# A change to a kernel

A Trainium2 kernel in raw Bass. Each change is traced through the code before it is run; then its result is given, and at the end why.

## The inputs

From the reference program:

~~~python
kernel_name = 'mk_seq_postln_d2_jaxref_r8_af72a7'
~~~

The reference program's inputs, by name, type and shape:

~~~text
L0_attn_x: float32 [2, 1024, 256]
L0_attn_Wq: float32 [256, 256]
L0_attn_bq: float32 [256]
L0_attn_Wk: float32 [256, 64]
L0_attn_bk: float32 [64]
L0_attn_Wv: float32 [256, 64]
L0_attn_bv: float32 [64]
L0_attn_Wo: float32 [256, 256]
L0_attn_bo: float32 [256]
L0_attn_alpha: float32 [16]
L0_ffn_weight: float32 [256, 256]
L0_ffn_bias: float32 [256]
L1_attn_Wq: float32 [256, 256]
L1_attn_bq: float32 [256]
L1_attn_Wk: float32 [256, 256]
L1_attn_bk: float32 [256]
L1_attn_Wv: float32 [256, 256]
L1_attn_bv: float32 [256]
L1_attn_Wo: float32 [256, 256]
L1_attn_bo: float32 [256]
L1_ffn_gate_w: float32 [8, 256]
L1_ffn_wg: float32 [8, 256, 128]
L1_ffn_wu: float32 [8, 256, 128]
L1_ffn_wd: float32 [8, 128, 256]
L1_ffn_sg: float32 [256, 256]
L1_ffn_su: float32 [256, 256]
L1_ffn_sd: float32 [256, 256]
~~~

## The kernel

This version passes the check below. Parts that the changes do not touch are left out, as marked.

~~~python
from contextlib import ExitStack
import numpy as np
import concourse.bass as bass
from concourse import mybir
F32 = mybir.dt.float32
BF16 = mybir.dt.bfloat16
I32 = mybir.dt.int32
U32 = mybir.dt.uint32
ACT = mybir.ActivationFunctionType
ALU = mybir.AluOpType
AX = mybir.AxisListType
P = 128
# ... lines 13 to 17 left out
CH = CT * P
NT = NB * TPB
NC = NT // CT
HEADS = 16
HD = 16
GH = 4
NG = HEADS // GH
# ... lines 25 to 29 left out
TILES = {0: 3, 1: 4}
# ... lines 31 to 38 left out
NY = HEADS + NG
# ... lines 40 to 51 left out
def build(nc, a, out):
    ctx = ExitStack()
    with ctx:
# ... lines 55 to 58 left out
        ps = ctx.enter_context(nc.psum_tensor("ps", [P, 8, 512], F32))
        ident = sb("ident", [P, P])
        identb = sb("identb", [P, P], BF16)
        none = sb("none", [1, CH], BF16)
# ... lines 63 to 69 left out
        raw = sb("raw", [P, CH])
        vstat = sb("vstat", [P, 2, TPB, GH, 32])
        probs = sb("probs", [P, PRING, GH, CH])
        den = sb("den", [P, CH])
        rsum = sb("rsum", [P, 2, CH // 32, 2])
# ... lines 75 to 83 left out
        alpha = sb("alpha", [P, NY])
# ... lines 85 to 138 left out
        ynT = probs_mem[0:3 * NY, 4608:5120].bitcast(BF16).rearrange("p (b n) -> p b n", b=2)
        ysp = probs_mem[:, 5120:5360].bitcast(BF16).rearrange("p (b t n) -> p b t n", b=2, t=CT)
        spread = probs_mem[0:3 * NY, 5376:5568].bitcast(BF16).rearrange("p (t n) -> p t n", t=TILES[0])
# ... lines 142 to 173 left out
        def xT_copy(m):
            return (xT0[:, :, m * CH:(m + 1) * CH], xT_in[:, :, m * CH:(m + 1) * CH])
        loads = {
            "qkv": [(w0qkv, a["w0qkv"].rearrange("(k p) n -> p k n", p=P)), (b_qk[0][:, :], a["b_qk0"]),
                    (none[:, :], a["zeros"][0:1, 0:CH])],
            "x0": [xT_copy(0)],
            "w4": [(w4raw, a["w4"].rearrange("(k p) n -> p k n", p=P)), (identb[:, :], a["identb"])],
            "head": [(hsum[:, :], a["hsum"]), (b_v[:, :], a["b_v0"].to_broadcast([P, NG * HD])),
                     (alpha[:, :], a["alpha"].to_broadcast([P, NY])), (spread, a["spread"])],
# ... lines 183 to 198 left out
        def loaded(eng, group):
            eng.wait_ge(s_load[group], 16 * len(loads[group]))
# ... lines 201 to 393 left out
                def col(n, m=0):
                    return small[:, 5, 16 * m + 4 * n:16 * m + 4 * n + 4]
                def wide(s):
                    return s.rearrange("p (t o) -> p t o", o=1).to_broadcast([P, CT, EXPERTS])
                dve.wait_ge(self.s_soft, FIRST + m + 1)
                k.then(vec.tensor_reduce(col(1), v(2), AX.X, ALU.add))
                k.then(vec.reciprocal(col(1), col(1)))
                k.then(vec.tensor_tensor(v(0), v(2), wide(col(1)), ALU.mult))
                alone(dve)
                for t in range(CT):
                    last = vec.max(small[:, 3, 8 * t:8 * t + 8], small[:, 0, 8 * t:8 * t + 8])
                k.then(last)
                alone(dve)
                idx = small[:, 4, 0:32].bitcast(U32)
                for t in range(CT):
                    last = vec.max_index(idx[:, 8 * t:8 * t + 8], small[:, 3, 8 * t:8 * t + 8],
                                         small[:, 0, 8 * t:8 * t + 8])
                k.then(last)
                top = v(3)
                i4 = idx.rearrange("p (t e) -> p t e", t=CT)
                vec.tensor_copy(small[:, 5, 32:40].rearrange("p (t m) -> p t m", t=CT), i4[:, :, 0:2])
                k.then(vec.tensor_tensor(col(2), top[:, :, 0], top[:, :, 1], ALU.add))
                pick = small[:, 5, 32:40].rearrange("p (t m) -> p t m", t=CT)
                io = iota8[:, None, :].to_broadcast([P, CT, EXPERTS])
                k.then(vec.reciprocal(col(2), col(2)))
                vec.tensor_tensor(col(0, 1), top[:, :, 0], col(2), ALU.mult)
                vec.tensor_tensor(col(1, 1), top[:, :, 1], col(2), ALU.mult)
                vec.tensor_tensor(v(0), io, pick[:, :, 0:1].to_broadcast([P, CT, EXPERTS]), ALU.is_equal)
                k.then(vec.tensor_tensor(v(1), io, pick[:, :, 1:2].to_broadcast([P, CT, EXPERTS]),
                                         ALU.is_equal))
                vec.tensor_tensor(v(0), v(0), wide(col(0, 1)), ALU.mult)
                k.then(vec.tensor_tensor(v(1), v(1), wide(col(1, 1)), ALU.mult))
                k.then(vec.tensor_tensor(v(0), v(0), v(1), ALU.add))
                k.then(vec.tensor_copy(cws[:, :, 0:8], v(0)))
                k.then(vec.tensor_tensor(v(1), v(0), cws[:, :, 0:8], ALU.subtract))
                k.then(vec.tensor_copy(cws[:, :, 8:16], v(1)))
                vec.tensor_tensor(cws[:, :, 16:24], v(1), cws[:, :, 8:16], ALU.subtract).then_inc(self.s_cws, 1)
                assert k.n + 1 == GATE_COUNT, k.n
            def first_turn(self, pe, kk):
                pe.wait_ge(self.s_xs, FIRST + 1)
                if kk == 1:
                    pe.wait_ge(self.s_half_xT, 1)
                for t in range(CT):
                    last = nc.tensor.transpose(ps[:, 7, t * P:(t + 1) * P], xs[:, t, kk * P:(kk + 1) * P], ident[:, :])
                last.then_inc(self.s_half_turned, 1)
            def first_logits(self, pe):
                pe.wait_ge(self.s_half_xT, 2)
                self.logits(pe, 0, 7)
            def first_x(self, dve, s_norm):
                dve.wait_ge(s_norm, FIRST + 1)
                nc.vector.tensor_copy(xs, x_of(0)).then_inc(self.s_xs, 1)
                nc.vector.memset(cws[:, :, 24:32], 0.0).then_inc(self.s_unused, 1)
            def first_xT(self, dve):
                for kk in range(2):
                    dve.wait_ge(self.s_half_turned, kk + 1)
                    nc.vector.tensor_copy(xT[:, kk, :], ps[:, 7, :]).then_inc(self.s_half_xT, 1)
                dve.sem_inc(self.s_xt_ps, 1)
                dve.wait_ge(self.s_half_xT, 2)
                dve.sem_inc(self.s_xT, 1)
                dve.wait_ge(self.s_unused, 1)
                self.shift(dve, 0, 7)
        s_parts = [sem(f"s_parts{layer}") for layer in range(2)]
        s_v, s_bo = sem("s_v1"), sem("s_bo")
        YN_COUNT, YN_HALF = 18, 11
        s_longest, s_flag = ([sem(f"{name}{layer}") for layer in range(2)] for name in ("s_longest", "s_flag"))
        def decide(dve):
            nc.vector.tensor_reduce(guard[:, 0:1], alpha[:, 0:HEADS], AX.X, ALU.max, apply_absolute_value=True
                                    ).then_inc(s_longest[0], 1)
            dve.wait_ge(s_longest[0], 1)
            nc.vector.tensor_scalar(flag[:, :], guard[:, 0:1], BOUND, None, ALU.is_gt).then_inc(s_flag[0], 1)
        def head():
            NTL = TILES[0]
            NU = NTL * NC
            s_w4, s_yn = loop_sem("s_w4"), loop_sem("s_yn")
            s_w4q, s_w4t, s_w4k = sem("s_w4q"), sem("s_w4t"), sem("s_w4k")
            s_a, s_a_read, s_rot, s_kept, s_sq = sem("s_a0"), sem("s_a_read"), sem("s_rot0"), sem("s_kept"), sem("s_sq0")
            s_n2, s_n2_read = sem("s_n2"), sem("s_n2_read")
            s_ysp, s_ynt, s_ynk = sem("s_ysp"), sem("s_ynt"), sem("s_ynk")
            s_bc, s_qn = sem("s_bc"), sem("s_qn")
            s_hi, s_rest, s_mid = sem("s_hi0"), sem("s_rest0"), sem("s_mid0")
# ... lines 474 to 480 stand in the diff
                return u // NTL, u % NTL
            def part(u, term):
# ... lines 483 to 488 stand in the diff
                return ops_mem[:, o:o + 512]
            @on("tensor")
            def _(pe):
                def room(m, n):
                    if AT[m, n] >= 2:
                        pe.wait_ge(s_a_read, AT[m, n] - 1)
                def projected(u):
                    m, n = unit(u)
                    room(m, n)
                    for kk in range(2):
                        last = nc.tensor.matmul(ps[:, A + AT[m, n] % 2, :], w0qkv[:, kk, n * P:(n + 1) * P],
                                                xT0[:, kk, m * CH:(m + 1) * CH], start=kk == 0, stop=kk == 1)
                    last.then_inc(s_a, 1)
                def values(m):
                    room(m, NTL)
                    for t in range(CT):
                        for kk in range(2):
                            last = nc.tensor.matmul(ps[:, A + AT[m, NTL] % 2, t * 64:(t + 1) * 64],
                                                    xT0[:, kk, m * CH + t * P:m * CH + (t + 1) * P],
                                                    w0qkv[:, kk, 3 * P:3 * P + 64], start=kk == 0, stop=kk == 1)
                    last.then_inc(s_a, 1)
                def begin(u):
                    if u >= 2:
                        pe.wait_ge(s_sq, u - 1)
                    nc.tensor.matmul(ps[:, R + u % 2, :], none[:, 0:P], none[:, :], start=True, stop=False
                                     ).then_inc(s_begun, 1)
                def rotate(u):
                    pe.wait_ge(s_a_read, AT[unit(u)] + 1)
                    nc.tensor.matmul(ps[:, R + u % 2, :], perm[:, :], u_sin[:, u % 2, :], start=False, stop=True
                                     ).then_inc(s_rot, 1)
                def lengths(u):
                    m, n = unit(u)
# ... lines 521 to 528 stand in the diff
                                                sq0[:, u % 8, t * P:(t + 1) * P],
                                                hsum[:, 0:8] if n < 2 else hsum[:, 8:12], start=True, stop=True)
# ... lines 531 to 545 stand in the diff
                                     ).then_inc(s_bc, 1)
                loaded(pe, "qkv")
                for u in range(NU + LATER + 2):
                    if u < NU:
                        if u % NTL == 0:
# ... lines 551 to 556 stand in the diff
                        spread_factors(u - LATER)
                    if 0 <= u - 1 < NU:
# ... lines 559 to 568 stand in the diff
                        values(2)
                        values(3)
                    if u == 3:
                        pe.wait_ge(s_w4q, 1)
                        pt = ps[:, S, 0:256].bitcast(BF16)
                        for kk in range(2):
                            for r in range(2):
                                last = nc.tensor.transpose(pt[:, kk * C + r * P:kk * C + (r + 1) * P],
                                                           w4a[:, r, kk * P:(kk + 1) * P], identb[:, :])
                        last.then_inc(s_w4t, 1)
                loaded(pe, "late")
            @on("scalar")
            def _(act):
                def keep(u):
                    act.wait_ge(s_rot, u + 1)
                    nc.scalar.copy(rot(u), ps[:, R + u % 2, :]).then_inc(s_kept, 1)
                    if u >= 8:
                        act.wait_ge(s_n2, u - 7)
                    nc.scalar.activation(sq0[:, u % 8, :], ps[:, R + u % 2, :], ACT.Square).then_inc(s_sq, 1)
                def keep_hi(u):
                    act.wait_ge(s_qn, u + 1)
                    nc.scalar.copy(part(u, 0), ps[:, S + u % 3, :]).then_inc(s_hi, 1)
                def keep_mid(u):
                    act.wait_ge(s_rest, u + 1)
                    nc.scalar.copy(part(u, 1), rest[:, u % 2, :]).then_inc(s_mid, 1)
                for u in range(NU + LATER + 2):
                    if 0 <= u - LATER < NU and (u - LATER) % NTL == 0:
                        m = (u - LATER) // NTL
# ... lines 597 to 603 stand in the diff
                        keep_hi(u - LATER)
                    if 0 <= u - LATER - 1 < NU:
                        keep_mid(u - LATER - 1)
                loaded(act, "late")
            @on("gpsimd")
            def _(pool):
                nc.gpsimd.memset(vstat[:, 0, :, :, HD:32], 1.0)
                nc.gpsimd.memset(vstat[:, 1, :, :, 0:HD], 1.0)
                nc.gpsimd.memset(rsum[:, :, :, :], 0.0)
                for u in range(NU):
                    pool.wait_ge(s_mid, u + 1)
                    nc.gpsimd.tensor_tensor(part(u, 2), rest[:, u % 2, :], part(u, 1), ALU.subtract).then_inc(s_lo, 1)
            @on("vector")
            def _(dve):
                vec = nc.vector
                def turned(u):
                    m, n = unit(u)
                    dve.wait_ge(s_a, AT[m, n] + 1)
                    dve.wait_ge(s_begun, u + 1)
                    for o, r in ((ps[:, R + u % 2, :], 0), (u_sin[:, u % 2, :], 1)):
                        last = vec.scalar_tensor_tensor(out=o, in0=ps[:, A + AT[m, n] % 2, :],
                                                        scalar=b_qk[0][:, n:n + 1],
                                                        in1=rope[:, r, m % 2 * CH:(m % 2 + 1) * CH],
                                                        op0=ALU.add, op1=ALU.mult)
                    last.then_inc(s_a_read, 1)
                def normalised(u):
                    dve.wait_ge(s_bc, u + 1)
                    dve.wait_ge(s_kept, u + 1)
                    vec.tensor_tensor(ps[:, S + u % 3, :], ps[:, S + u % 3, :], rot(u), ALU.mult).then_inc(s_qn, 1)
                def less_hi(u):
                    dve.wait_ge(s_hi, u + 1)
                    if u >= 2:
                        dve.wait_ge(s_lo, u - 1)
                    vec.tensor_tensor(rest[:, u % 2, :], ps[:, S + u % 3, :], part(u, 0), ALU.subtract
                                      ).then_inc(s_rest, 1)
                def values(m):
                    dve.wait_ge(s_a, AT[m, NTL] + 1)
                    dst = vres[:, m // 2 * NG:(m // 2 + 1) * NG, m % 2 * CT:(m % 2 + 1) * CT, 0:HD]
                    bias = b_v[:, :].rearrange("p (g n) -> p g n", g=NG)
                    bank = A + AT[m, NTL] % 2
                    for t in range(CT):
                        last = vec.tensor_tensor(dst[:, :, t, :],
                                                 ps[:, bank, t * 64:(t + 1) * 64].rearrange("p (g n) -> p g n", g=NG),
                                                 bias, ALU.add)
                    last.then_inc(s_a_read, 1)
                def factors(m, half):
                    f, y, t, r = (small[:, n, 0:CT * NY] for n in range(4))
                    y3 = y.rearrange("p (t n) -> p t n", t=CT)
                    r3 = r.rearrange("p (t n) -> p t n", t=CT)
                    if half == 0:
                        k = Count(dve, s_yn, m * YN_COUNT)
                        dve.wait_ge(s_n2, NTL * (m + 1))
                        alone(dve)
                        k.then(vec.tensor_scalar(f, ps[:, N, 0:CT * NY], 1e-30, None, ALU.max))
                        dve.sem_inc(s_n2_read, 1)
                        rsqrt(k, y, f, t)
                        assert k.n == YN_HALF, k.n
                        return
                    k = Count(dve, s_yn, m * YN_COUNT + YN_HALF)
                    k.then(vec.tensor_tensor(f, f, y, ALU.mult))
                    k.then(vec.tensor_scalar(f, f, 1e-6, None, ALU.add))
                    k.then(vec.reciprocal(y, f))
                    k.then(vec.tensor_tensor(y3, y3, alpha[:, None, :].to_broadcast([P, CT, NY]), ALU.mult))
                    if m >= 2:
                        dve.wait_ge(s_ynt, m - 1)
                    yp = ysp[:, m % 2, :, :]
                    k.then(vec.tensor_copy(yp[:, :, 0:NY], y3))
                    k.then(vec.tensor_tensor(r3, y3, yp[:, :, 0:NY], ALU.subtract))
                    k.then(vec.tensor_copy(yp[:, :, NY:2 * NY], r3))
                    vec.tensor_tensor(yp[:, :, 2 * NY:3 * NY], r3, yp[:, :, NY:2 * NY], ALU.subtract
                                      ).then_inc(s_ysp, 1)
                    assert k.n == YN_COUNT - YN_HALF, k.n
                loaded(dve, "qkv")
                loaded(dve, "rope")
                for u in range(NU + LATER + 2):
                    if u == 2:
                        loaded(dve, "w4")
                        mxfp4(Count(dve, s_w4), w4raw, w4a, 2, (quant1, quant2), lambda: turned(2)).then_inc(s_w4q, 1)
                    elif u < NU:
                        turned(u)
                    if u < 2 * NTL and u % NTL == NTL - 1:
                        if u < NTL:
                            loaded(dve, "head")
                            decide(dve)
                        values(u // NTL)
                    if u == 5:
                        dve.wait_ge(s_w4t, 1)
                        vec.tensor_copy(wq4[:, :, :], ps[:, S, 0:256].bitcast(BF16).rearrange("p (k n) -> p k n", k=2)
                                        ).then_inc(s_w4k, 1)
                    if 0 <= u - LATER < NU:
                        normalised(u - LATER)
                    if 0 <= u - LATER - 1 < NU:
                        less_hi(u - LATER - 1)
                    if u % NTL == 1 and 1 <= u // NTL <= NC:
                        factors(u // NTL - 1, 0)
                    if u % NTL == 2 and 1 <= u // NTL <= NC:
                        factors(u // NTL - 1, 1)
                    if u == NU + 2:
                        values(2)
                        values(3)
                loaded(dve, "late")
            def banks_free(pe):
                pe.wait_ge(s_a_read, len(ORDER))
                pe.wait_ge(s_sq, NU)
                yield
                pe.wait_ge(s_rest, NU)
# ... lines 710 to 714 left out
        def width(s):
            c, kt = STEPS[s]
            return CH - P * max(kt - 4 * c, 0)
        TOGETHER = [GH if 2 * width(s) <= CH else 2 for s in range(NS)]
# ... lines 719 to 878 left out
        def attention(layer, ops, first, banks_free, buffer_free, gates=None, finish=None):
# ... lines 880 to 911 left out
            def normalise(dve, i, c):
# ... lines 913 to 918 left out
                k.then(nc.vector.transpose(den[:, :].rearrange("p (j a r) -> p j a r", a=2, r=HD),
                                           rsum[:, buf, :, :, None].to_broadcast([P, CH // 32, 2, HD])))
                nc.vector.tensor_tensor(yT[:, i, c * CH:(c + 1) * CH], raw[:, :], den[:, :],
# ... lines 922 to 958 left out
            def _(pe):
                def scores(i, s):
                    c, kt = STEPS[s]
                    lo = CH - width(s)
                    buf = i % 2
                    for j in range(GH // TOGETHER[s]):
# ... lines 965 to 967 left out
                        for h in range(TOGETHER[s] * j, TOGETHER[s] * (j + 1)):
                            o = h % 2 * (CH - lo) if TOGETHER[s] == GH else 0
                            bank = 2 * (n % 3) + (h // 2 if TOGETHER[s] == GH else h % 2)
                            last = nc.tensor.matmul(ps[:, bank, o:o + CH - lo],
                                                    kT[0:KDIM, buf, h if kh == GH else 0, kt * P:(kt + 1) * P],
                                                    qT[0:KDIM, buf, h, c * CH + lo:(c + 1) * CH],
                                                    start=True, stop=True)
                        last.then_inc(s_scores, 1)
                def values_product(i, s):
# ... lines 977 to 984 left out
                    for h in range(GH):
                        last = nc.tensor.matmul(ps[32 * h:32 * h + 32, av_bank(i, c), lo:CH],
                                                vstat[:, i % 2, kt, h if kh == GH else 0, :],
                                                probs[:, s % PRING, h, 0:CH - lo],
# ... lines 989 to 1023 left out
            def _(act):
                for i in range(NI):
                    for s, (c, kt) in enumerate(STEPS):
# ... lines 1027 to 1038 left out
                        for j in range(GH // TOGETHER[s]):
                            n = NEXP * i + EXPS[s] + j
                            act.wait_ge(s_scores, n + 1)
                            o = probs[:, s % PRING, TOGETHER[s] * j:TOGETHER[s] * (j + 1), 0:CH - lo]
                            banks = ps[:, 2 * (n % 3):2 * (n % 3) + 2, :]
                            if TOGETHER[s] == GH:
                                o = o.rearrange("p (b h) n -> p b h n", b=2)
                                banks = banks[:, :, 0:2 * (CH - lo)].rearrange("p b (h n) -> p b h n", h=2)
                            else:
                                banks = banks[:, :, 0:CH - lo]
# ... lines 1049 to 1052 left out
            def _(pool):
                for i in range(NI):
# ... lines 1055 to 1059 left out
                    for d, s in enumerate(DIAG):
# ... lines 1061 to 1066 left out
                        if 1 <= i <= (NC if layer == 0 else 2) and d == 3:
                            if layer == 0 and i == 1:
                                loaded(pool, "x")
                                loaded(pool, "late")
# ... lines 1071 to 1089 left out
        def middle(first, bank_free, outputs_there):
            NTL = TILES[1]
# ... lines 1092 to 1097 left out
            s_hi, s_sq, s_rest, s_mid = sem("s_hi1"), sem("s_sq1"), sem("s_rest1"), sem("s_mid1")
# ... lines 1099 to 1102 left out
            def part(c, n, term):
                t, i = (tq, n) if n < 2 else (tk, n - 2)
                return t[:, term, i, c * CH:(c + 1) * CH]
            @on("tensor")
            def _(pe):
                def turned_a4(c):
# ... lines 1109 to 1112 left out
                    for t in range(CT):
                        for kk in range(2):
                            last = nc.tensor.transpose(pt[:, kk * CH + t * P:kk * CH + (t + 1) * P],
# ... lines 1116 to 1141 left out
                def values(c, half):
                    pe.wait_ge(s_xT1, c + 1)
                    if c > 0 and half == 0:
                        pe.wait_ge(s_turned, NTL * c)
# ... lines 1146 to 1153 left out
                def projected(c, n):
                    u = NTL * c + n
# ... lines 1156 to 1163 left out
                    if u >= 2:
                        pe.wait_ge(s_sq, u - 1)
                        pe.wait_ge(s_rest, u - 1)
                    nc.tensor.matmul(ps[:, R + u % 2, :], none[:, 0:P], none[:, :], start=True, stop=False
                                     ).then_inc(s_begun, 1)
                def rotate(c, n):
                    u = NTL * c + n
# ... lines 1171 to 1173 left out
                def lengths(c):
                    pe.wait_ge(s_sq, NTL * (c + 1))
                    pe.wait_ge(s_turned, NTL * (c + 1))
                    for n in range(NTL):
                        last = nc.tensor.matmul(ps[32 * n:32 * n + 32, A + 1, :], hsumb[:, :], sq1[:, n, :],
                                                start=True, stop=True)
                    last.then_inc(s_nps, 1)
# ... lines 1181 to 1183 left out
                for c in range(NC):
# ... lines 1185 to 1201 left out
                    lengths(c)
# ... lines 1203 to 1208 left out
            def _(act):
                def turned_back(c):
# ... lines 1211 to 1213 left out
                    nc.scalar.copy(aT, ps[:, B, :].bitcast(BF16).rearrange("p (k n) -> p k n", k=2)).then_inc(s_aT, 1)
# ... lines 1215 to 1219 left out
                def keep_hi(c, n):
                    u = NTL * c + n
                    act.wait_ge(s_rot, u + 1)
                    nc.scalar.copy(part(c, n, 0), ps[:, R + u % 2, :]).then_inc(s_hi, 1)
# ... lines 1224 to 1226 left out
                def keep_mid(c, n):
                    u = NTL * c + n
                    act.wait_ge(s_rest, u + 1)
                    nc.scalar.copy(part(c, n, 1), rest[:, u % 2, :]).then_inc(s_mid, 1)
                turned_back(0)
                norms(0)
                for c in range(NC):
                    act.wait_ge(s_xt_ps, c + 1)
                    if c > 0:
                        act.wait_ge(s_a, NTL * c)
                    nc.scalar.copy(xT1, ps[:, B:B + 2, :]).then_inc(s_xT1, 1)
                    for half in range(2):
                        act.wait_ge(s_vps, 2 * c + half + 1)
                        t0 = c % 2 * CT + 2 * half
                        nc.scalar.copy(
# ... lines 1242 to 1256 left out
            def _(pool):
# ... lines 1258 to 1265 left out
                def keep_lo(c, n):
                    u = NTL * c + n
# ... lines 1268 to 1273 left out
                for c in range(NC):
# ... lines 1275 to 1278 left out
                    for n in range(NTL):
                        keep_lo(c, n)
            @on("vector")
            def _(dve):
                vec = nc.vector
                def rotated(c, n):
                    u = NTL * c + n
                    dve.wait_ge(s_a, u + 1)
                    dve.wait_ge(s_begun, u + 1)
                    for o, r in ((ps[:, R + u % 2, :], 0), (u_sin[:, u % 2, :], 1)):
                        last = vec.scalar_tensor_tensor(out=o, in0=ps[:, A + n % 2, :], scalar=b_qk[1][:, n:n + 1],
                                                        in1=rope[:, r, c % 2 * CH:(c % 2 + 1) * CH],
                                                        op0=ALU.add, op1=ALU.mult)
                    last.then_inc(s_turned, 1)
                def less_hi(c, n):
                    u = NTL * c + n
# ... lines 1295 to 1298 left out
                    vec.tensor_tensor(rest[:, u % 2, :], ps[:, R + u % 2, :], part(c, n, 0), ALU.subtract
                                      ).then_inc(s_rest, 1)
# ... lines 1301 to 1366 left out
        def tail(first, gates_of, bank_free, outputs_there, layer=1):
# ... lines 1368 to 1393 left out
            def _(act):
                def stage_x(m):
                    act.wait_ge(s_norm, FIRST + m + 1)
                    act.wait_ge(s_xt_ps, FIRST + m)
                    nc.scalar.copy(xs, x_of(m)).then_inc(s_xs, 1)
                def gates(m):
                    act.wait_ge(s_xt_ps, FIRST + m + 1)
                    nc.scalar.copy(xT, ps[:, 2:4, :]).then_inc(s_xT, 1)
                    gates_of.exp(act, m)
                def body(c, before, behind):
                    for e in range(NE):
# ... lines 1405 to 1408 left out
                        if e == (0 if before else 1):
                            act.wait_ge(s_cwt, FIRST + c + 1)
                            nc.scalar.copy(cwT, ps[0:32, 3, 0:256].bitcast(BF16)).then_inc(s_cwT, 1)
# ... lines 1412 to 1544 left out
        banks_free = head()
# ... lines 1546 to 1584 left out
def kernel(**inputs):
# ... lines 1586 to 1601 left out
    spread = np.zeros((3, NY, TILES[0], P), np.float32)
# ... lines 1603 to 1607 left out
    arrays = {
# ... lines 1609 to 1638 left out
        "spread": spread.reshape(3 * NY, TILES[0], P).astype(bf16),
# ... lines 1640 to 1652 left out
~~~

## The check

Each version is built for the chip and then run in the instruction-level simulator with its race detector on. The run must end, and the outputs must be finite and agree with the reference within bounds. A version can fail by a data race, a semaphore race, a deadlock, NaN or inf, wrong values, a read of memory that it has not written, or a refusal by the build. The simulator fills memory that was never written with NaN and refuses most reads of bytes that still belong to an earlier tile.

## Change 1, to the kernel above

~~~diff
--- before.py
+++ after.py
@@ -474,7 +474,7 @@
             s_begun = sem("s_begun")
             s_lo = s_parts[0]
             A, R, S, N = 0, 2, 4, 7
-            LATER = 7
+            LATER = 5
             ORDER = [(m, n) for m in range(NC) for n in range(NTL + 1) if n < NTL or m < 2] + [(2, NTL), (3, NTL)]
             AT = {mn: o for o, mn in enumerate(ORDER)}
             def unit(u):
@@ -483,6 +483,8 @@
                 m, n = unit(u)
                 t, i = (tq, n) if n < 2 else (tk0, 0)
                 return t[:, term, i, m * CH:(m + 1) * CH]
+            def turned_factors(m):
+                return ps[0:3 * NY, S + NTL * m % 3, 0:CH // 2].bitcast(BF16)
             def rot(u):
                 b, j = u // (NU // 2), u % (NU // 2)
                 o = 2048 * b + 512 * j if j < 4 else 4096 + 2048 * b + 512 * (j - 4)
@@ -521,8 +523,6 @@
                     pe.wait_ge(s_sq, u + 1)
                     if n == 0 and m > 0:
                         pe.wait_ge(s_n2_read, m)
-                    if n == 2 and m > 0:
-                        pe.wait_ge(s_ynk, m)
                     lo, w = (8 * n, 8) if n < 2 else (HEADS, NG)
                     for t in range(CT):
                         last = nc.tensor.matmul(ps[:, N, t * NY + lo:t * NY + lo + w],
@@ -531,15 +531,17 @@
                     last.then_inc(s_n2, 1)
                 def factors(m):
                     pe.wait_ge(s_ysp, m + 1)
+                    if m > 0:
+                        pe.wait_ge(s_rest, NTL * m - 2)
+                    else:
+                        pe.wait_ge(s_w4k, 1)
                     for t in range(CT):
-                        last = nc.tensor.transpose(ps[0:3 * NY, N, 256:512].bitcast(BF16)[:, t * P:(t + 1) * P],
+                        last = nc.tensor.transpose(turned_factors(m)[:, t * P:(t + 1) * P],
                                                    ysp[:, m % 2, t, :], identb[:, :])
                     last.then_inc(s_ynt, 1)
                 def spread_factors(u):
                     m, n = unit(u)
                     pe.wait_ge(s_ynk, m + 1)
-                    if u == 0:
-                        pe.wait_ge(s_w4k, 1)
                     if u >= 3:
                         pe.wait_ge(s_rest, u - 2)
                     nc.tensor.matmul(ps[:, S + u % 3, :], spread[:, n, :], ynT[:, m % 2, :], start=True, stop=True
@@ -551,6 +553,10 @@
                             loaded(pe, f"x{u // NTL}")
                         projected(u)
                         begin(u)
+                    if 0 <= u - 2 < NU:
+                        if u == 2:
+                            loaded(pe, "head")
+                        lengths(u - 2)
                     if 0 <= u - LATER < NU:
                         if (u - LATER) % NTL == 0:
                             factors((u - LATER) // NTL)
@@ -559,10 +565,6 @@
                         if u == 1:
                             loaded(pe, "rope")
                         rotate(u - 1)
-                    if 0 <= u - 2 < NU:
-                        if u == 2:
-                            loaded(pe, "head")
-                        lengths(u - 2)
                     if u < 2 * NTL and u % NTL == NTL - 1:
                         values(u // NTL)
                     if u == NU + 2:
@@ -597,7 +599,7 @@
                         act.wait_ge(s_ynt, m + 1)
                         if m >= 2:
                             act.wait_ge(s_bc, NTL * (m - 1))
-                        nc.scalar.copy(ynT[:, m % 2, :], ps[0:3 * NY, N, 256:512].bitcast(BF16)).then_inc(s_ynk, 1)
+                        nc.scalar.copy(ynT[:, m % 2, :], turned_factors(m)).then_inc(s_ynk, 1)
                     if 0 <= u - 1 < NU:
                         keep(u - 1)
                     if 0 <= u - LATER < NU:
~~~

### Trace

1. The diff, hunk by hunk.
- `LATER` goes from 7 to 5. It sets the trip of `factors`, `spread_factors`, the `ynT` copy, `keep_hi`, `keep_mid`, `normalised` and `less_hi` on tensor, scalar and vector.
- New `turned_factors(m)`: `ps[0:3 * NY, S + NTL * m % 3, 0:CH // 2].bitcast(BF16)`.
- `lengths` loses `wait_ge(s_ynk, m)` for n == 2; it writes bank N = 7.
- `factors(m)` on tensor gains `wait_ge(s_rest, NTL * m - 2)` for m > 0 and `wait_ge(s_w4k, 1)` for m = 0; its transposes move from bank 7 to `turned_factors(m)`.
- `spread_factors` loses the `s_w4k` wait of u == 0.
- In the tensor loop, `lengths(u - 2)` moves from after `rotate(u - 1)` to before `factors`.
- The scalar copy into `ynT` reads `turned_factors(m)`.
- No hunk touches the vector block.

2. Constants. `NTL = TILES[0]` = 3 and `HEADS` = 16, `GH` = 4, so `NG` = 4, `NY` = 20 and 3·NY = 60. The 512-column operands (`ps[:, R + u % 2, :]` against `none[:, :]`) give CH = 512 and CT = 4. In `turned_factors`, `*` and `%` have equal precedence and bind left to right: (3m) % 3 = 0, so the bank is always S = 4. Columns 0:256 fp32 are 512 bf16 elements, four transposes of 128. The scalar copy moves a [60, 512] view into `ynT[:, m % 2, :]`, which also has 60 partitions and 512 columns. Shapes match, and ScalarE may read PSUM in bf16 at an element-aligned address.

3. Does the moved transpose overwrite live data in bank 4? The earlier users are the w4 transposes `pt = ps[:, S, 0:256]` and the units 0, 3, 6, ... through `S + u % 3`. For m = 0, vector reads the w4 transposes with the copy that increments `s_w4k`, and `factors(0)` waits for that. For m = 1, `s_rest` >= 1 means `less_hi(0)` has finished, and that itself followed `s_hi` >= 1, so both readers of unit 0 are done. For m = 2, `s_rest` >= 4 covers unit 3. Then `spread_factors(3m)` overwrites the bank only after `s_ynk` >= m + 1, which the scalar copy increments at completion. Bank 4 is ordered.

4. Does removing the `s_w4k` wait from `spread_factors(0)` expose anything? `factors(0)` waits for it earlier on the same queue, and units 1 and 2 use banks 5 and 6. Closed by `pe.wait_ge(s_w4k, 1)`.

5. Does removing `wait_ge(s_ynk, m)` from `lengths` expose bank 7? That wait kept the matmuls away from the scalar read of columns 256:512, which no longer takes place. The remaining reader is the vector `tensor_scalar(f, ps[:, N, 0:CT * NY], ...)`, columns 0:80. The line `pe.wait_ge(s_n2_read, m)` at n == 0 guards it, and vector issues `dve.sem_inc(s_n2_read, 1)` after `k.then(...)`; the body of `k.then` is left out, so whether it waits there is not visible.

6. Tensor, trips 0 to 4, with the new order. Trip 2 runs `lengths(0)`, which waits `s_sq` >= 1. Its source is `keep(0)` on scalar at trip 1, after `rotate(0)` at tensor trip 1. Trip 4 runs `lengths(2)`, bringing `s_n2` to 3. Vector trip 4 has u % 3 = 1 and u // 3 = 1, so `factors(0, 0)` runs and needs `s_n2` >= 3. Vector then raises `s_n2_read` to 1. Nothing blocks so far.

7. Tensor, trip 5. `projected(5)` and `begin(5)` run (`begin(5)` needs `s_sq` >= 4 from `keep(3)`, scalar trip 4, after `rotate(3)`, tensor trip 4). `lengths(3)` needs `s_sq` >= 4 and `s_n2_read` >= 1, both available. Next, (5 − 5) % 3 == 0 calls `factors(0)`, whose first line is `pe.wait_ge(s_ysp, m + 1)`, that is `s_ysp` >= 1. Which vector trip makes that increment, and is anything ahead of it?

8. The only increment of `s_ysp` ends vector `factors(m, 1)`. It is called under `if u % NTL == 2 and 1 <= u // NTL <= NC`, with m = u // 3 − 1. For m = 0 that is u = 5, the same trip. Inside trip 5 vector runs, in program order:
- `turned(5)`: needs `s_a` for unit 5 and `s_begun` >= 6, both posted by tensor before its block.
- `values(1)`: u = 5 < 6 and u % 3 == 2; its `s_a` count needs the tensor `values(1)`, which comes later in tensor trip 5, behind `factors(0)`.
- `dve.wait_ge(s_w4t, 1)` and the `s_w4k` copy.
- `if 0 <= u - LATER < NU: normalised(u - LATER)`, now `normalised(0)`.
- `factors(0, 1)`, last.

9. Two waits therefore stand in front of `factors(0, 1)`. First, `values(1)` waits `s_a` >= AT[1, 3] + 1. ORDER gives (0,0..3), (1,0..3), so AT[1, 3] = 7 and the wait is for 8. Through tensor trip 5 before `factors`, `s_a` has six `projected` and one `values(0)` increments, 7 in all. The eighth comes from tensor `values(1)`, issued after `factors(0)` in that trip. Tensor is stopped at `s_ysp` >= 1. That already closes a cycle: vector waits for `s_a` = 8, tensor waits for `s_ysp` = 1.

10. Second, even past that, `normalised(0)` waits `s_bc` >= 1. The increment is in `spread_factors(0)`, which waits `s_ynk` >= 1, from the scalar copy after `s_ynt` >= 1, from tensor `factors(0)` after `s_ysp` >= 1, from vector `factors(0, 1)`, which stands behind `normalised(0)`. A second cycle. Under the old `LATER` = 7, tensor reached `factors(0)` at trip 7 and vector reached `normalised(0)` at trip 7, both after trip 5, so neither cycle existed.

11. Could another increment free either wait? `s_ysp`, `s_ynt`, `s_ynk` and `s_bc` are created in `head` with `sem(...)` and each has one printed increment site in it. Scalar cannot help: at trip 5 it stops at `act.wait_ge(s_ynt, m + 1)` ahead of `keep(4)`. GpSimd waits on `s_mid`, which follows `s_rest`. All are stuck before any race could matter.

12. Weighing. The bank and semaphore edits of steps 3 to 5 hold as far as their lines are printed. The changed `LATER` puts the tensor wait on `s_ysp` and the vector wait on `s_bc` in the trip that must first produce `s_ysp`. The blockage depends only on program order, so it is expected on every schedule. The forecast is a deadlock in trip 5 of `head`.

Verdict before the run: it deadlocks (chance of passing: 2 in 100).

### Result

The version deadlocked.

~~~text
DeadlockException: Deadlock detected!
simulate(): machine quiescent with 34 timeline(s) still parked — deadlock:
  core 0 I-1148: parked on SemWait { wait: SyncWait { sync_type: semaphore, id: 159, ant_name: Some("s_ynt"), wait_mode: sem_ge_imm, wait_value: Some(1), wait_reg: None }, receive_overhead_ns: 8 }
  core 0 I-2468: parked on SemWait { wait: SyncWait { sync_type: semaphore, id: 151, ant_name: Some("s_a0"), wait_mode: sem_ge_imm, wait_value: Some(8), wait_reg: None }, receive_overhead_ns: 7 }
[cut]
~~~

## Trying a fix

Steps 9 and 10 found this: vector is parked on `s_a0` for 8, scalar on `s_ynt` for 1; the cut message hides tensor. Both cycles must open: tensor `values(1)` before its `factors(0)`, vector `factors(0, 1)` before `normalised(0)`. Reordering keeps `LATER = 5`.

~~~diff
--- before.py
+++ after.py
@@ -558,4 +558,6 @@
                             loaded(pe, "head")
                         lengths(u - 2)
+                    if u < 2 * NTL and u % NTL == NTL - 1:
+                        values(u // NTL)
                     if 0 <= u - LATER < NU:
                         if (u - LATER) % NTL == 0:
@@ -566,6 +568,4 @@
                             loaded(pe, "rope")
                         rotate(u - 1)
-                    if u < 2 * NTL and u % NTL == NTL - 1:
-                        values(u // NTL)
                     if u == NU + 2:
                         values(2)
@@ -693,4 +693,6 @@
                         vec.tensor_copy(wq4[:, :, :], ps[:, S, 0:256].bitcast(BF16).rearrange("p (k n) -> p k n", k=2)
                                         ).then_inc(s_w4k, 1)
+                    if u % NTL == 2 and 1 <= u // NTL <= NC:
+                        factors(u // NTL - 1, 1)
                     if 0 <= u - LATER < NU:
                         normalised(u - LATER)
@@ -699,6 +701,4 @@
                     if u % NTL == 1 and 1 <= u // NTL <= NC:
                         factors(u // NTL - 1, 0)
-                    if u % NTL == 2 and 1 <= u // NTL <= NC:
-                        factors(u // NTL - 1, 1)
                     if u == NU + 2:
                         values(2)
~~~

In trip 5 tensor posts the eighth `s_a` before it waits for `s_ysp`, and vector posts `s_ysp` before it waits for `s_bc`. In trips 8, 11 and 14 too, vector posts `s_ysp` before it waits for `s_bc`. Tensor `values(1)` needs only `s_a_read` >= 6, which trip 4 supplies. The calls of vector `factors` keep their order, so the `s_yn` counts stand. The remaining risk is an alias or an ordering in left-out lines that the earlier trips expose; it looks small. Chance of passing: 87 in 100.

The patched version passed the check.

The run confirms that no wait is left without its producer: `head` now runs to its end with `LATER = 5` (simulator only, not a chip). The patch cures the fault by reordering and adds no wait. It gives up that tensor `values` follows `rotate`, and that `normalised` and `less_hi` precede vector `factors(m, 1)`. The two moves were run only together. The bank 4 view and the dropped waits stay.

## Why change 1 failed

The rule is from the code: each engine's program stops at its own wait, so if the increment that the wait needs is placed later in that program, or behind another engine's wait that only that later part can satisfy, it never comes. Before the change, distance protected these lines: at `LATER = 7` tensor met `factors(0)` and vector met `normalised(0)` only in trip 7. A chip would hang too (not run); the Trainium skill's page on debugging hangs names unsatisfiable semaphore waits as a cause.

The trace in hindsight. The forecast was right, and by the true cause. Step 9 decided it, and its count of 7 increments against a wait for 8 holds when recounted. Step 11's claim that scalar stops at `s_ynt` holds as well.

Step 10's second cycle, through `s_bc`, is sound by the code but is not reached in the failing run, since vector parks earlier. The patched version opens it by placing vector `factors(0, 1)` ahead of `normalised(0)`; no run tested that move alone.

Step 5 left open the body of `k.then`, which is not printed, and the deadlock does not settle it. The patched version keeps the moved PSUM view and the dropped waits of steps 3 to 5, and passes the check with them.

To carry over. When a change shortens the lag between stages of a software-pipelined loop, write out each engine's program order for the first trip that runs the later stage and for every other trip that takes different branches, and check that every wait's producer does not stand behind that same wait, directly or through another engine.
